# A change to a kernel

A Trainium2 kernel in raw Bass. Each change is traced through the code before it is run; then its result is given, and at the end why.

## The inputs

From the reference program:

~~~python
kernel_name = 'mk_seq_preln_d1_jaxref_r8_98e748'
_drawn_inputs = setup_inputs
def setup_inputs(seed: int=0):
    np.random.seed(seed)
    _w = jnp.asarray
    def _L0_attn_setup():
        import jax, jax.numpy as jnp
        import numpy as np
        FEATS = 128
        HEAD = 16
        HEAD_DIM = FEATS // HEAD
        EPS = 1e-12
        def _l2norm(t):
            n = jnp.sqrt(jnp.sum(t * t, axis=-1, keepdims=True))
            return t / jnp.maximum(n, EPS)
        key = jax.random.key(seed)
        ks = jax.random.split(key, 10)
        s = 0.02
        inp = {'x': jax.random.normal(ks[0], (4, 256, FEATS), dtype=jnp.float32), 'Wq': jax.random.normal(ks[1], (FEATS, FEATS), dtype=jnp.float32) * s, 'bq': jnp.zeros((FEATS,), dtype=jnp.float32), 'Wk': jax.random.normal(ks[2], (FEATS, FEATS), dtype=jnp.float32) * s, 'bk': jnp.zeros((FEATS,), dtype=jnp.float32), 'Wv': jax.random.normal(ks[3], (FEATS, FEATS), dtype=jnp.float32) * s, 'bv': jnp.zeros((FEATS,), dtype=jnp.float32), 'Wo': jax.random.normal(ks[4], (FEATS, FEATS), dtype=jnp.float32) * s, 'bo': jnp.zeros((FEATS,), dtype=jnp.float32), 'm': jnp.full((HEAD,), 0.5, dtype=jnp.float32)}
        return inp
    _L0_attn_in = _L0_attn_setup()
    def _L0_ffn_setup():
        import jax, jax.numpy as jnp
        import numpy as np
        B, S, H, E, K = (4, 256, 128, 8, 2)
        F = 4 * H
        key = jax.random.key(seed)
        ks = jax.random.split(key, 6)
        s_h = 1.0 / np.sqrt(H)
        s_f = 1.0 / np.sqrt(F)
        return {'x': jax.random.normal(ks[0], (B, S, H), dtype=jnp.float32), 'Wg': jax.random.uniform(ks[1], (E, H), minval=-s_h, maxval=s_h, dtype=jnp.float32), 'w1': jax.random.uniform(ks[2], (E, H, F), minval=-s_h, maxval=s_h, dtype=jnp.float32), 'b1': jax.random.uniform(ks[3], (E, F), minval=-s_h, maxval=s_h, dtype=jnp.float32), 'w2': jax.random.uniform(ks[4], (E, F, H), minval=-s_f, maxval=s_f, dtype=jnp.float32), 'b2': jax.random.uniform(ks[5], (E, H), minval=-s_f, maxval=s_f, dtype=jnp.float32)}
    _L0_ffn_in = _L0_ffn_setup()
    _d = {'L0_attn_x': _L0_attn_in['x'], 'L0_attn_Wq': _L0_attn_in['Wq'], 'L0_attn_bq': _L0_attn_in['bq'], 'L0_attn_Wk': _L0_attn_in['Wk'], 'L0_attn_bk': _L0_attn_in['bk'], 'L0_attn_Wv': _L0_attn_in['Wv'], 'L0_attn_bv': _L0_attn_in['bv'], 'L0_attn_Wo': _L0_attn_in['Wo'], 'L0_attn_bo': _L0_attn_in['bo'], 'L0_attn_m': _L0_attn_in['m'], 'L0_ffn_Wg': _L0_ffn_in['Wg'], 'L0_ffn_w1': _L0_ffn_in['w1'], 'L0_ffn_b1': _L0_ffn_in['b1'], 'L0_ffn_w2': _L0_ffn_in['w2'], 'L0_ffn_b2': _L0_ffn_in['b2']}
    _x0 = _d['L0_attn_x']
    _d['L0_attn_x'] = jax.random.normal(jax.random.fold_in(jax.random.key(seed), 1), (16, 256, 128), dtype=_x0.dtype)
    del _x0
    return _d
def setup_inputs(seed=0):
    import zlib
    import numpy as np
    out = dict(_drawn_inputs(seed))
    spreads = {'L0_attn_bq': (0.0, 0.597),
     'L0_attn_bk': (0.0, 0.298),
     'L0_attn_bv': (0.0, 0.297),
     'L0_attn_bo': (0.0, 0.1),
     'L0_attn_m': (0.5, 0.6)}
    factors = {'L0_attn_Wk': 3.393, 'L0_attn_Wv': 3.557, 'L0_ffn_b1': 8.0, 'L0_ffn_b2': 6.768}
    for name, (base, spread) in spreads.items():
        noise = np.random.default_rng([zlib.crc32(name.encode()), seed]).standard_normal(out[name].shape)
        drawn = base * np.exp(spread * noise) if base else spread * noise
        out[name] = jnp.asarray(drawn.astype(out[name].dtype))
    for name, factor in factors.items():
        out[name] = (out[name] * factor).astype(out[name].dtype)
    return out
~~~

## The kernel

This version passes the check below. Parts that the changes do not touch are left out, as marked.

~~~python
from contextlib import ExitStack
import numpy as np
import concourse.bass as bass
from concourse import mybir
P = 128
F32 = mybir.dt.float32
F32R = mybir.dt.float32r
BF16 = mybir.dt.bfloat16
I32 = mybir.dt.int32
ALU = mybir.AluOpType
ACT = mybir.ActivationFunctionType
AX = mybir.AxisListType.X
LN_EPS = 1e-5
L2_EPS = 1e-12
def moe_block(nc, x, Wq, bq, Wk, bk, Wv, bv, Wo, bo, m, Wg, w1, b1, w2, b2, out, xs, ys):
    NB, S, D = x.shape
    HEADS = m.shape[0]
    HD = D // HEADS
    E, _, F = w1.shape
    FC = F // P
    K = 2
    T = NB * S
    NT = T // P
    G = 4
    NG = NT // G
    BG = G * P // S
    TB = S // P
    R = 2
    SLOT = R * P
    REGION = T + SLOT
    ROW = D + 1
    NS = K * T // SLOT + E - 1
    ESH = (E - 1).bit_length()
    U = 8
    NR = (NS + 1) // U
    V = 11
    NREST = NS - E
    SENT_OUT = K * T
    AHEAD = 3
    EARLY = NG - 3
    SCATTERED = 16 * G * K
    CHUNKS = [(0, 1), (1, 2), (2, NG // 2), (NG // 2, NG)]
# ... lines 43 to 46 left out
    with ExitStack() as ctx:
        def sb(name, shape, dt=F32):
            return ctx.enter_context(nc.sbuf_tensor(name, shape, dt))
        def pb(name, shape, dt=F32):
            return ctx.enter_context(nc.psum_tensor(name, shape, dt))
        def sem(name):
            return ctx.enter_context(nc.semaphore(name))
# ... lines 54 to 61 left out
        bob = sb("bob", [1, D + E])
# ... lines 63 to 69 left out
        b1s = sb("b1s", [E * FC, P])
        b1c = sb("b1c", [P, E * FC])
        mcol = sb("mcol", [P, 1])
        ident = sb("ident", [P, P])
        headmask = sb("headmask", [P, P])
        negmean = sb("negmean", [P, P])
        onerow = sb("onerow", [1, P])
        tri = sb("tri", [P, P], BF16)
        ones = sb("ones", [P, P], BF16)
        eps = sb("eps", [P, 1])
        warm = sb("warm", [P, 2])
        enum = sb("enum", [P, G, K, E])
        enumi = sb("enumi", [P, G, K, E], I32)
        regbase = sb("regbase", [P, G, E])
        regbasei = sb("regbasei", [P, G, E], I32)
        dest = sb("dest", [P, NT, K], I32)
        sidx = sb("sidx", [1, NREST])
        sidxi = sb("sidxi", [1, NREST], I32)
# ... lines 88 to 117 left out
        bestall = sb("bestall", [P, NT, E])
        bidx = sb("bidx", [P, G, E], mybir.dt.uint32)
        sel = sb("sel", [P, 2, G, K, E])
        mask = sb("mask", [P, NG, G, E], BF16)
        pos = sb("pos", [P, G, E])
        spos = sb("spos", [P, G, K, E])
        slot = sb("slot", [P, 2, G, K], I32)
        cnt = sb("cnt", [1, E])
        cnti = sb("cnti", [1, E], I32)
# ... lines 127 to 136 left out
        least = sb("least", [1, 2])
        go = sb("go", [1, 2], I32)
        RING = 7 * P
# ... lines 140 to 146 left out
        ptab = sb("ptab", [1, E], I32)
# ... lines 148 to 151 left out
        xt = [ring[:, j * R * ROW:(j + 1) * R * ROW].rearrange("p (a f) -> p a f", a=R) for j in range(V)]
        xTh = sb("xTh", [P, 2, SLOT], F32R)
        xTl = sb("xTl", [P, 2, SLOT], F32R)
        hThl = sb("hThl", [P, 2, 2, FC, SLOT], F32R)
        hTh, hTl = hThl[:, 0], hThl[:, 1]
        hT = w1s[:].rearrange("p e f -> p (e f)")[:, 0:2 * FC * SLOT].rearrange("p (q c t) -> p q c t", q=2, c=FC)
        stage = sb("stage", [P, 2, 2, F], F32R)
# ... lines 159 to 170 left out
        psQ = pb("psQ", [P, 512])
        psKV = pb("psKV", [P, 512])
        psG = pb("psG", [P, 512])
        psO = pb("psO", [P, 1024])
        psXK, psMT = psKV[:, 0:BG * D], psKV[:, BG * D:2 * BG * D]
        psGM = psG[:, 0:BG * (D + E)].rearrange("p (b f) -> p b f", b=BG)
        psPos = psG[:, 320:320 + G * E].rearrange("p (g e) -> p g e", g=G)
        psCnt = psQ[0:1, 64:64 + E]
        psUX = psG[:, 352:352 + G * E].rearrange("p (g e) -> p g e", g=G)
        psO4 = psO[:].rearrange("p (a q) -> p a q", a=2)[:, :, 0:2 * (D + E)].rearrange("p a (b f) -> p a b f", b=2)
        psXT = [psX[:, 0:SLOT], psO[:, 512:512 + SLOT]]
# ... lines 182 to 196 left out
        s_w = sem("s_w")
        s_ws = sem("s_ws")
        s_bo = sem("s_bo")
        s_w2h = sem("s_w2h")
        s_w2l = sem("s_w2l")
        s_st1 = sem("s_st1")
        s_half1 = sem("s_half1")
# ... lines 204 to 239 left out
        s_mask = sem("s_mask")
        s_row = sem("s_row")
        s_psW = sem("s_psW")
        s_b1 = sem("s_b1")
# ... lines 244 to 247 left out
        s_pos = sem("s_pos")
        s_sp = sem("s_sp")
        s_slot = sem("s_slot")
        s_scat = [sem(f"s_scat{i}") for i in range(2)]
        s_go = sem("s_go")
        s_cnt = sem("s_cnt")
        s_tb = sem("s_tb")
        s_ptab = sem("s_ptab")
        s_tab = sem("s_tab")
# ... lines 257 to 281 left out
        def after(eng, s, v):
            if not isinstance(v, int) or v > 0:
                eng.wait_ge(s, v)
        STEPS = range(-2, NG + 4)
        XSTEPS = [c[0] for c in CHUNKS]
        def group(g):
            return 0 <= g < NG
        def chunk(g):
            return [g in range(*c) for c in CHUNKS].index(True)
        def experts(eng, i):
            v = eng.value_load(epack[0:1, i:i + 1], min_val=0, max_val=E ** U - 1)
            return {i * U + j: (v >> (j * ESH)) & (E - 1) for j in range(U) if i * U + j < NS}
        def tiles_of(t, g):
            return t[:, bass.ds(g * G, G)]
        @block.sync
        def _(sp):
            def vector(v):
                return v.rearrange("(a f) -> a f", a=1)
# ... lines 300 to 314 left out
            for c in (2, 3):
                at = slice(CHUNKS[c][0] * BG, CHUNKS[c][1] * BG)
                sp.dma_start(xin_v[:, at], x_v[:, at]).then_inc(s_xin[c], 16)
            sp.dma_start(b1s[:], b1.rearrange("e (c p) -> (e c) p", p=P)).then_inc(s_wb, 16)
            sp.dma_start(w1s[:], w1.rearrange("e d f -> d e f")).then_inc(s_wb, 16)
            sp.dma_start(w2s[:].rearrange("p e (c d) -> p e c d", c=FC),
                         w2.rearrange("e (c p) d -> p e c d", p=P)).then_inc(s_w2, 16)
            sp.dma_start(b2bc[:], b2.partition_broadcast(P)).then_inc(s_b2, 16)
            for p in range(2):
                sp.wait_ge(s_scat[p], (EARLY + 1 - p) // 2 * SCATTERED)
            sp.wait_ge(s_go, 4)
            arrived = [sp.value_load(go[0:1, p:p + 1], min_val=(EARLY + 1 - p) // 2 * SCATTERED, max_val=NG // 2 * SCATTERED)
                       for p in range(2)]
            sp.wait_ge(s_x2, EARLY + 1)
            sp.wait_ge(s_xn, EARLY + 1)
            for p in range(2):
                sp.wait_ge(s_scat[p], arrived[p])
            def load(s, r):
                v = s % V
                after(sp, s_back[v], 16 * R * (s // V))
                sp.dma_start(xt[v], xs[bass.ds(r, SLOT), :].rearrange("(p a) f -> p a f", a=R)).then_inc(s_xt[v], 16)
            for s in range(E):
                load(s, s * REGION)
            sp.wait_ge(s_pad, 16 * 2 * R)
            sp.wait_ge(s_ptab, 1)
            for e in range(E):
                r = sp.value_load(ptab[0:1, e:e + 1], min_val=0, max_val=E * REGION - SLOT)
                sp.dma_start(xs[bass.ds(r, SLOT), :], xs[E * REGION:E * REGION + SLOT, :]).then_inc(s_pad2, 16)
            def region_row(s):
                return sp.value_load(rtab[0:1, s - E:s - E + 1], min_val=0, max_val=E * REGION)
            def weights(s):
                e = sp.value_load(etab[0:1, s - E:s - E + 1], min_val=0, max_val=E - 1)
                sp.wait_ge(s_psH, 2 * (s - 1))
                sp.dma_start(stage_v[:, s % 2:s % 2 + 1], w1hl_v[:, bass.ds(e, 1), :, :]).then_inc(s_stage[s % 2], 16)
# ... lines 349 to 370 left out
        def _(pool):
            pool.memset(ident[:], 0.0)
            pool.memset(negmean[:], -1.0 / D)
            pool.memset(onerow[:], 1.0 / D)
            pool.memset(eps[:], LN_EPS)
            pool.memset(headmask[:], 1.0)
            pool.memset(tri[:], 1.0)
            pool.memset(padrow[:], 0.0)
# ... lines 379 to 390 left out
            pool.affine_select(out=hm, in_=hm, compare_op=ALU.is_ge, fill=0.0, base=0,
                               pattern=[[-HD, HEADS], [0, HD]], channel_multiplier=1).then_inc(s_const, 1)
            pool.wait_ge(s_const, 1)
            pool.affine_select(out=hm, in_=hm, compare_op=ALU.is_ge, fill=0.0, base=HD - 1,
                               pattern=[[HD, HEADS], [0, HD]], channel_multiplier=-1).then_inc(s_const, 1)
            pool.iota(padrow[:, D:ROW].bitcast(I32), pattern=[[0, 1]], base=SENT_OUT,
                      channel_multiplier=0).then_inc(s_zero, 1)
            pool.iota(enumi[:], pattern=[[0, G], [0, K], [1, E]], base=0, channel_multiplier=0)
            pool.iota(regbasei[:], pattern=[[0, G], [REGION, E]], base=0, channel_multiplier=0)
            pool.iota(dest[:], pattern=[[K * S, NB], [K, TB], [1, K]], base=0,
                      channel_multiplier=K * TB)
            pool.iota(sidxi[:], pattern=[[1, NREST]], base=0, channel_multiplier=0).then_inc(s_iota, 1)
            xs_bound = pool.to_reg(E * REGION - 1)
            ys_bound = pool.to_reg(K * T - 1)
# ... lines 405 to 425 left out
        def _(pe):
            def centred(dst, src, bias):
                mm = pe.matmul(dst, negmean[:], src, start=True, stop=bias is None)
                if bias is not None:
                    mm = pe.matmul(dst, onerow[:], bias, start=False, stop=True)
                return mm
# ... lines 432 to 446 left out
            def turn_x(g):
                if group(g):
                    after(pe, s_qT, g - 1)
                    if g == 0:
                        pe.wait_ge(s_ws, 2)
                    pe.wait_ge(s_xn, g + 1)
                    for j in range(G):
                        mm = pe.transpose(psX[:, j * P:(j + 1) * P], xn[:, g % 2, j, :], ident[:])
                    mm.then_inc(s_psX, 1)
            def project(g):
                if group(g):
                    pe.wait_ge(s_xnT, g + 1)
                    if g == 0:
                        pe.wait_ge(s_w, 3)
                    after(pe, s_qk, g)
                    for j in range(G):
                        mm = pe.matmul(psQK[:, j * 2 * D:(j + 1) * 2 * D], xnT[:, j, :], wqk[:], start=True, stop=True)
                    mm.then_inc(s_psQK, 1)
            def share_of_x(g):
                if group(g):
                    pe.wait_ge(s_xnT, g + 1)
                    after(pe, s_gm, g)
                    after(pe, s_pos, g - 1)
                    for j in range(G):
                        mm = pe.matmul(psUX[:, j, :], xnT[:, j, :], wgT[:], start=True, stop=True)
                    mm.then_inc(s_psU, 1)
            def keys_of_x(g):
                if group(g):
                    pe.wait_ge(s_qk, g + 1)
                    after(pe, s_mt, g)
                    for b in range(BG):
                        for t in range(TB):
                            mm = pe.matmul(psXK[:, b * D:(b + 1) * D], xn[:, g % 2, b * TB + t, :],
                                           qk[:, g % 2, b * TB + t, D:2 * D], start=t == 0, stop=t == TB - 1)
                    mm.then_inc(s_psXK, 1)
            def turn_q(g):
                if group(g):
                    pe.wait_ge(s_qk, g + 1)
                    after(pe, s_qT, g)
                    pe.wait_ge(s_xnT, min(g + 2, NG))
                    for j in range(G):
                        mm = pe.transpose(psX[:, j * P:(j + 1) * P], qk[:, g % 2, j, 0:D], ident[:])
                    mm.then_inc(s_psQ, 1)
            def values(g):
                if group(g):
                    pe.wait_ge(s_xk, g + 1)
                    pe.matmul(psMT, wv[:], xk[:], start=True, stop=True).then_inc(s_psMT, 1)
            def out_weights(g):
                if group(g):
                    pe.wait_ge(s_mt, g + 1)
                    pe.wait_ge(s_ux, g + 1)
                    for b in range(BG):
                        mm = pe.matmul(psGM[:, b, :], mt[:, b * D:(b + 1) * D], wog[:], start=True, stop=True)
                    mm.then_inc(s_psGM, 1)
            def attend(g):
                if group(g):
                    after(pe, s_x2, g)
                    if g == 0:
                        pe.wait_ge(s_ws, 4)
                    for a in range(G // 2):
                        pe.matmul(psO4[:, a], onerow[:], bob[:].unsqueeze(1).to_broadcast([1, 2, D + E]),
                                  start=True, stop=False)
                    pe.wait_ge(s_qT, g + 1)
                    pe.wait_ge(s_gm, g + 1)
                    for j in range(G):
                        mm = pe.matmul(psO4[:, j // 2, j % 2, :], qT[:, j, :], gm[:, j // TB, :], start=False, stop=j % 2 == 1)
                    mm.then_inc(s_psO, 1)
            def places(g):
                if group(g):
                    if g == EARLY:
                        pe.wait_ge(s_b1, 1)
                        counts(0, g)
                    after(pe, s_pos, g)
                    pe.wait_ge(s_gm, min(g + 2, NG))
                    for h in range(g):
                        for j in range(G):
                            pe.matmul(psPos, ones[:], mask[:, h, j:j + 1, :].to_broadcast([P, G, E]),
                                      start=h == 0 and j == 0, stop=False)
                    if g == NG - 1:
                        pe.wait_ge(s_go, 1)
                        counts(0, g)
                    pe.wait_ge(s_mask, g + 1)
                    pe.matmul(psPos, tri[:], mask[:, g], start=g == 0, stop=False)
                    for j in range(G - 1):
                        mm = pe.matmul(psPos[:, j + 1:G, :], ones[:], mask[:, g, j:j + 1, :].to_broadcast([P, G - 1 - j, E]),
                                       start=False, stop=j == G - 2)
                    mm.then_inc(s_psPos, 1)
            def counts(lo, hi):
                for h in range(lo, hi):
                    for j in range(G):
                        mm = pe.matmul(psCnt, ones[:, 0:1], mask[:, h, j, :], start=h == 0 and j == 0,
                                       stop=j == G - 1 and (h == NG - 1 or h == EARLY - 1 and hi == EARLY))
                return mm
            def turn_b1():
                pe.wait_ge(s_wb, 16 * 2)
                pe.transpose(psQ[:, 0:E * FC], b1s[:], ident[0:E * FC, 0:E * FC]).then_inc(s_psW, 1)
            def count():
                counts(NG - 1, NG).then_inc(s_cnt, 1)
            def warm_up():
                pe.wait_ge(s_qT, NG)
                for _ in range(12):
                    pe.matmul(psX[:], ones[:], ones[:].unsqueeze(1).to_broadcast([P, G, P]), start=True, stop=True)
            for n in STEPS:
                if n == 2:
                    turn_b1()
                out_weights(n - 1)
                turn_x(n + 1)
                if n - 2 == NG - 1:
                    warm_up()
                places(n - 2)
                if n - 2 == NG - 1:
                    count()
                attend(n - 1)
                share_of_x(n)
                keys_of_x(n)
                project(n + 1)
                turn_q(n)
                values(n)
            pe.wait_ge(s_x2, NG)
            pe.wait_ge(s_b1, 1)
            def turn_in(s):
                q, v = s % 2, s % V
                pe.wait_ge(s_xt[v], (s // V + 1) * 16)
                after(pe, s_xTl, s - 1)
                for a in range(R):
                    mm = pe.transpose(psXT[q][:, a * P:(a + 1) * P], xt[v][:, a, 0:D], ident[:])
                mm.then_inc(s_psXT, 1)
            def up(s):
                q = s % 2
                if s == 1:
                    pe.wait_ge(s_tb, 1)
                if s < E:
                    pe.wait_ge(s_w1l, s + 1)
# ... lines 580 to 625 left out
        def _(act):
# ... lines 627 to 629 left out
            act.wait_ge(s_eb, 3)
            act.activation(mcol[:], mcol[:], ACT.Exp, scale=-float(np.log(S))).then_inc(s_eb, 1)
            def rows(g):
                if group(g):
                    after(act, s_scat[g % 2], g // 2 * SCATTERED)
                    act.wait_ge(s_shift2, g + 1)
                    for j in range(G):
                        t = g * G + j
                        a = act.activation(row[:, g % 2, j, :, 0:D], x2[:, t:t + 1, :].to_broadcast([P, K, D]),
                                           ACT.Identity, bias=shift2[:, t:t + 1], scale=rstd2[:, t:t + 1])
                    a.then_inc(s_row, 1)
            def turned_x(g):
                if group(g):
                    act.wait_ge(s_psX, g + 1)
                    after(act, s_psU, g)
                    act.copy(xnT[:], psX[:].rearrange("p (g t) -> p g t", g=G)).then_inc(s_xnT, 1)
            def deviation_of_x(c):
                at = slice(CHUNKS[c][0] * G, CHUNKS[c][1] * G)
                act.wait_ge(s_var1, c + 1)
                act.activation(std1[:, at], var1[:, at], ACT.Sqrt, bias=eps[:, 0:1], scale=1.0 / D).then_inc(s_std1, 1)
            def deviation_of_x2(g):
                if group(g):
                    act.wait_ge(s_var2, g + 1)
                    act.activation(std2[:], var2[:], ACT.Sqrt, bias=eps[:, 0:1], scale=1.0 / D).then_inc(s_std2, 1)
            def squares(g):
                if group(g):
                    act.wait_ge(s_psQK, g + 1)
                    after(act, s_n2r, g)
                    act.activation(sq[:].rearrange("p a d -> p (a d)"), psQK[:], ACT.Square).then_inc(s_sq, 1)
            def keys(g):
                if group(g):
                    act.wait_ge(s_psXK, g + 1)
                    act.copy(xk[:], psXK).then_inc(s_xk, 1)
            def normalised(g):
                if group(g):
                    act.wait_ge(s_shift1, chunk(g) + 1)
                    for j in range(G):
                        t = g * G + j
                        a = act.activation(xn[:, g % 2, j, :], xin[:, t, :], ACT.Identity,
                                           bias=shift1[:, t:t + 1], scale=rstd1[:, t:t + 1])
                    a.then_inc(s_xn, 1)
            def turned_q(g):
                if group(g):
                    act.wait_ge(s_psQ, g + 1)
                    act.copy(qT[:], psX[:].rearrange("p (g t) -> p g t", g=G)).then_inc(s_qT, 1)
            def norms(g):
                if group(g):
                    act.wait_ge(s_n2, g + 1)
                    act.activation(nrm[:], n2[:], ACT.Sqrt).then_inc(s_nrm, 1)
            def out_weights(g):
                if group(g):
                    act.wait_ge(s_psGM, g + 1)
                    act.copy(gm[:], psGM).then_inc(s_gm, 1)
            def high_w1(e):
                if 0 <= e < E:
                    act.wait_ge(s_wb, 16 * 2)
                    act.copy(w1hl[:, e, 0, :], w1s[:, e, :]).then_inc(s_w1h, 1)
            def high_w2(e):
                if 0 <= e < E:
                    act.wait_ge(s_w2, 16)
                    act.copy(w2p[:, e, :, 0, :], w2s[:, e, :].rearrange("p (c d) -> p c d", c=FC)).then_inc(s_w2h, 1)
            for n in STEPS:
                out_weights(n - 2)
                rows(n - 3)
                turned_x(n)
                keys(n - 1)
                high_w2(n - 2)
# ... lines 697 to 712 left out
            def turned_in(s):
                act.wait_ge(s_psXT, s + 1)
                after(act, s_psH, 2 * (s - 1))
                act.copy(xTh[:, s % 2, :], psXT[s % 2]).then_inc(s_xTh, 1)
# ... lines 717 to 726 left out
            def high(s):
                q = s % 2
                after(act, s_psY, s - 1)
                for i in range(2):
                    act.wait_ge(s_h, 2 * s + i + 1)
                    act.copy(hTh[:, q, 2 * i:2 * i + 2, :], hT[:, q, 2 * i:2 * i + 2, :]).then_inc(s_hTh, 1)
# ... lines 733 to 756 left out
        def _(dve):
# ... lines 758 to 766 left out
            def weights():
                dve.wait_ge(s_pw, 1)
                dve.tensor_copy(wgT[:], psQ[:, 0:E]).then_inc(s_ws, 1)
                dve.wait_ge(s_pw, 2)
                dve.tensor_copy(woT[:], psX[:, 0:D]).then_inc(s_ws, 1)
                dve.wait_ge(s_pw, 3)
                dve.tensor_tensor(wqk[:], psQK[:, 0:2 * D], wqk[:], ALU.add).then_inc(s_w, 1)
                dve.wait_ge(s_pw, 4)
                dve.tensor_tensor(wv[:], psO[:, 0:D], wv[:], ALU.add).then_inc(s_w, 1)
                dve.wait_ge(s_pw, 5)
                dve.tensor_tensor(wgT[:], psG[:, 0:E], wgT[:], ALU.add).then_inc(s_w, 1)
                dve.wait_ge(s_pw, 6)
                dve.wait_ge(s_bo, 32)
                dve.tensor_copy(wog[:, D:D + E], psKV[:, 0:E]).then_inc(s_ws, 1)
                dve.tensor_scalar(bob[0:1, 0:D], bob[0:1, 0:D], float(D), None, ALU.mult)
                dve.tensor_scalar(bob[0:1, D:D + E], psKV[0:1, E:2 * E], float(D), None, ALU.mult).then_inc(s_ws, 1)
                dve.wait_ge(s_eb, 4)
                dve.wait_ge(s_const, 2)
                dve.tensor_scalar(headmask[:], headmask[:], mcol[:, 0:1], None, ALU.mult).then_inc(s_cf, 1)
                dve.wait_ge(s_cf, 2)
                dve.wait_ge(s_ws, 4)
            def stats_of_x(c):
                lo, hi = CHUNKS[c][0] * G, CHUNKS[c][1] * G
                dve.wait_ge(s_xin[c], 16)
                for t in range(lo, hi):
                    b = dve.bn_stats(stats1[:, t, :], xin[:, t, :])
                b.then_inc(s_st1, 1)
# ... lines 794 to 803 left out
            def shift_of_x(c):
                at = slice(CHUNKS[c][0] * G, CHUNKS[c][1] * G)
                dve.wait_ge(s_std1, c + 1)
                dve.reciprocal(rstd1[:, at], std1[:, at]).then_inc(s_rstd1, 1)
                dve.scalar_tensor_tensor(out=mms1[:, at], in0=sv1[:, at, 0], scalar=0.5, in1=std1[:, at],
                                         op0=ALU.mult, op1=ALU.subtract).then_inc(s_rstd1, 1)
                dve.wait_ge(s_rstd1, 2 * c + 2)
                dve.scalar_tensor_tensor(out=shift1[:, at], in0=mms1[:, at], scalar=-1.0, in1=rstd1[:, at],
                                         op0=ALU.mult, op1=ALU.mult).then_inc(s_shift1, 1)
            def stats_of_x2(g):
                if group(g):
                    dve.wait_ge(s_x2, g + 1)
                    for j in range(G):
                        b = dve.bn_stats(stats2[:, j, :], tiles_of(x2, g)[:, j, :])
                    b.then_inc(s_st2, 1)
            def moments(g):
                if group(g):
                    dve.wait_ge(s_st2, g + 1)
                    dve.tensor_tensor(sv2[:], stats2[:, :, 1:3], stats2[:, :, 4:6], ALU.add)
                    dve.tensor_tensor(md2[:], stats2[:, :, 1], stats2[:, :, 4], ALU.subtract).then_inc(s_half2, 1)
            def squared(g):
                if group(g):
                    dve.wait_ge(s_half2, 2 * g + 1)
                    dve.tensor_tensor(md2[:], md2[:], md2[:], ALU.mult).then_inc(s_half2, 1)
            def variance(g):
                if group(g):
                    dve.wait_ge(s_half2, 2 * g + 2)
                    dve.scalar_tensor_tensor(out=var2[:], in0=md2[:], scalar=D / 4.0, in1=sv2[:, :, 1],
                                             op0=ALU.mult, op1=ALU.add).then_inc(s_var2, 1)
            def scale_and_shift(g):
                if group(g):
                    dve.wait_ge(s_std2, g + 1)
                    dve.reciprocal(tiles_of(rstd2, g), std2[:]).then_inc(s_rstd2, 1)
                    dve.wait_ge(s_rstd2, g + 1)
                    dve.scalar_tensor_tensor(out=tiles_of(shift2, g), in0=sv2[:, :, 0], scalar=-0.5, in1=tiles_of(rstd2, g),
                                             op0=ALU.mult, op1=ALU.mult).then_inc(s_shift2, 1)
            def sums_of_squares(g):
                if group(g):
                    dve.wait_ge(s_sq, g + 1)
                    dve.tensor_reduce(n2[:], sq[:], AX, ALU.add).then_inc(s_n2r, 1)
            def bounded(g):
                if group(g):
                    dve.wait_ge(s_n2r, g + 1)
                    dve.tensor_scalar(n2[:], n2[:], L2_EPS * L2_EPS, None, ALU.max).then_inc(s_n2, 1)
            def inverse_norms(g):
                if group(g):
                    dve.wait_ge(s_nrm, g + 1)
                    dve.reciprocal(rn[:], nrm[:]).then_inc(s_rn, 1)
            def unit_qk(g):
                if group(g):
                    dve.wait_ge(s_rn, g + 1)
                    dve.tensor_tensor(qk[:, g % 2].rearrange("p g (h d) -> p (g h) d", d=HD),
                                      psQK[:].rearrange("p (a d) -> p a d", d=HD),
                                      rn[:].unsqueeze(2).to_broadcast([P, G * 2 * HEADS, HD]), ALU.mult).then_inc(s_qk, 1)
            def heads(g):
                if group(g):
                    dve.wait_ge(s_psMT, g + 1)
                    dve.tensor_tensor(mt[:].rearrange("p (b f) -> p b f", b=BG),
                                      psMT.rearrange("p (b f) -> p b f", b=BG),
                                      headmask[:].unsqueeze(1).to_broadcast([P, BG, D]), ALU.mult).then_inc(s_mt, 1)
            def share_of_x(g):
                if group(g):
                    dve.wait_ge(s_psU, g + 1)
                    dve.tensor_tensor(tiles_of(uxall, g), psUX, tiles_of(std1, g).unsqueeze(2).to_broadcast([P, G, E]),
                                      ALU.mult).then_inc(s_ux, 1)
# ... lines 869 to 877 left out
            def largest(g):
                if group(g):
                    dve.wait_ge(s_u, g + 1)
                    for j in range(G):
                        b = dve.max(tiles_of(bestall, g)[:, j, :], u[:, j, :])
                    b.then_inc(s_best, 1)
            def where_largest(g):
                if group(g):
                    dve.wait_ge(s_best, g + 1)
                    for j in range(G):
                        b = dve.max_index(bidx[:, j, :], tiles_of(bestall, g)[:, j, :], u[:, j, :])
                    b.then_inc(s_bidx, 1)
            def chosen(g):
                if group(g):
                    dve.wait_ge(s_bidx, g + 1)
                    dve.tensor_tensor(sel[:, g % 2], enum[:], bidx[:, :, 0:K].unsqueeze(3).to_broadcast([P, G, K, E]),
                                      ALU.is_equal).then_inc(s_sel, 1)
            def either(g):
                if group(g):
                    dve.wait_ge(s_sel, g + 1)
                    dve.tensor_tensor(mask[:, g], sel[:, g % 2, :, 0, :], sel[:, g % 2, :, 1, :], ALU.add).then_inc(s_mask, 1)
            def places(g):
                if group(g):
                    dve.wait_ge(s_psPos, g + 1)
                    if g == EARLY:
                        dve.tensor_reduce(least[0:1, 0:1], psCnt, AX, ALU.min).then_inc(s_go, 1)
                    dve.tensor_tensor(pos[:], psPos, regbase[:], ALU.add).then_inc(s_pos, 1)
                    dve.wait_ge(s_pos, g + 1)
                    dve.tensor_tensor(spos[:], sel[:, g % 2], pos[:].unsqueeze(2).to_broadcast([P, G, K, E]),
                                      ALU.mult).then_inc(s_sp, 1)
                    dve.wait_ge(s_sp, g + 1)
                    after(dve, s_scat[g % 2], g // 2 * SCATTERED)
                    with nc.allow_low_precision(reason="row numbers below 2**24, summed in float32"):
                        dve.tensor_reduce(slot[:, g % 2], spos[:], AX, ALU.add)
                    dve.tensor_copy(row[:, g % 2, :, :, D:ROW].bitcast(I32).rearrange("p g k a -> p g (k a)"),
                                    dest[:, g * G:(g + 1) * G, :]).then_inc(s_slot, 1)
                    if g == EARLY:
                        dve.wait_ge(s_go, 1)
                        dve.tensor_scalar(least[0:1, 1:2], least[0:1, 0:1], float(SLOT), float(SCATTERED),
                                          ALU.is_lt, ALU.mult).then_inc(s_go, 1)
                        dve.wait_ge(s_go, 2)
                        for p in range(2):
                            landed = (EARLY + 1 - p) // 2
                            dve.tensor_scalar(go[0:1, p:p + 1], least[0:1, 1:2], float(NG // 2 - landed),
                                              float(landed * SCATTERED), ALU.mult, ALU.add).then_inc(s_go, 1)
            def turned_b1():
                dve.wait_ge(s_psW, 1)
                dve.tensor_copy(b1c[:], psQ[:, 0:E * FC]).then_inc(s_b1, 1)
            def low_w1(e):
                if 0 <= e < E:
                    dve.wait_ge(s_w1h, e + 1)
                    dve.tensor_tensor(w1hl[:, e, 1, :], w1s[:, e, :], w1hl[:, e, 0, :].bitcast(F32),
                                      ALU.subtract).then_inc(s_w1l, 1)
            def low_w2(e):
                if 0 <= e < E:
                    dve.wait_ge(s_w2h, e + 1)
                    dve.tensor_tensor(w2p[:, e, :, 1, :], w2s[:, e, :].rearrange("p (c d) -> p c d", c=FC),
                                      w2p[:, e, :, 0, :].bitcast(F32), ALU.subtract).then_inc(s_w2l, 1)
            def counted():
                dve.wait_ge(s_cnt, 1)
                dve.scalar_tensor_tensor(out=ptab[:], in0=psCnt, scalar=float(SLOT), in1=regbase[0:1, 0, :],
                                         op0=ALU.max, op1=ALU.add).then_inc(s_ptab, 1)
                dve.tensor_scalar(cnti[:], psCnt, float(SLOT - 1), None, ALU.add).then_inc(s_tb, 1)
                dve.wait_ge(s_tb, 1)
                dve.tensor_scalar(tilesi[:], cnti[:], SLOT.bit_length() - 1, None, ALU.logical_shift_right).then_inc(s_tb, 1)
            def further_tiles():
                dve.wait_ge(s_tb, 2)
                dve.tensor_scalar(tiles[:], tilesi[:], -1.0, 0.0, ALU.add, ALU.max).then_inc(s_tb, 1)
                dve.wait_ge(s_tb, 3)
                dve.tensor_tensor_scan(tend[:], onee[:], tiles[:], 0.0, ALU.mult, ALU.add)
                dve.tensor_scalar(tinc[:], tiles[:], -float(SLOT), float(REGION), ALU.mult, ALU.add).then_inc(s_tb, 1)
            def experts_passed():
                dve.wait_ge(s_tb, 4)
                dve.tensor_tensor(past[:], sidx[:].unsqueeze(2).to_broadcast([1, NREST, E]),
                                  tend[:].unsqueeze(1).to_broadcast([1, NREST, E]), ALU.is_ge).then_inc(s_tb, 1)
            def passed_rows():
                dve.wait_ge(s_tb, 5)
                dve.tensor_reduce(esum[:], past[:], AX, ALU.add)
                dve.tensor_tensor(pinc[:], past[:], tinc[:].unsqueeze(1).to_broadcast([1, NREST, E]),
                                  ALU.mult).then_inc(s_tb, 1)
            def expert_digits():
                dve.wait_ge(s_tb, 6)
                dve.tensor_scalar(etabf[0:1, E:NS], esum[:], float(E - 1), None, ALU.min)
                dve.tensor_reduce(rsum[:], pinc[:], AX, ALU.add).then_inc(s_tb, 1)
# ... lines 962 to 972 left out
            def log_gates():
                dve.tensor_tensor(dlog[:], bestall[:], bestall[:, :, 0:1].to_broadcast([P, NT, E]),
                                  ALU.subtract).then_inc(s_dt, 1)
                dve.wait_ge(s_dt, 1)
                dve.tensor_tensor(dlog[:], dlog[:], rstd2[:].unsqueeze(2).to_broadcast([P, NT, E]),
                                  ALU.mult).then_inc(s_dlog, 1)
            for n in STEPS:
# ... lines 980 to 997 left out
                largest(n - 1)
                stats_of_x2(n - 1)
                moments(n - 1)
                if n == 2:
                    turned_b1()
                squared(n - 1)
                low_w2(n - 2)
                variance(n - 1)
# ... lines 1006 to 1010 left out
            def turned_in(s):
                dve.wait_ge(s_xTh, s + 1)
                dve.tensor_tensor(xTl[:, s % 2, :], psXT[s % 2], xTh[:, s % 2, :].bitcast(F32),
                                  ALU.subtract).then_inc(s_xTl, 1)
            def low(s):
                q = s % 2
                for i in range(2):
                    dve.wait_ge(s_hTh, 2 * s + i + 1)
                    dve.tensor_tensor(hTl[:, q, 2 * i:2 * i + 2, :], hT[:, q, 2 * i:2 * i + 2, :],
                                      hTh[:, q, 2 * i:2 * i + 2, :].bitcast(F32), ALU.subtract).then_inc(s_hTl, 1)
            def result(s, e):
                v = s % V
                both = psY[s % 2].rearrange("p (a d) -> p a d", a=R)
                dve.wait_ge(s_psY, s + 1)
                after(dve, s_back[v], 16 * R * (s // V))
                dve.tensor_tensor(y[v], both[:, :, D:2 * D], b2bc[:, bass.ds(e, 1), :].to_broadcast([P, R, D]),
                                  ALU.add).then_inc(s_yl, 1)
            def result_high(s):
                both = psY[s % 2].rearrange("p (a d) -> p a d", a=R)
                dve.wait_ge(s_yl, s + 1)
                dve.tensor_tensor(y[s % V], both[:, :, 0:D], y[s % V], ALU.add).then_inc(s_y, 1)
            counted()
            dve.wait_ge(s_b2, 16)
            turned_in(0)
            turned_in(1)
# ... lines 1036 to 1066 left out
            def summed(b):
                dve.wait_ge(s_o0, b + 1)
                dve.wait_ge(s_o1, b + 1)
                o = x2[:, b * TB:(b + 1) * TB, :]
                dve.tensor_tensor(o, o, yback[b][:, :, 1, :], ALU.add).then_inc(s_o, 1)
# ... lines 1072 to 1081 left out
NAMES = ["x", "Wq", "bq", "Wk", "bk", "Wv", "bv", "Wo", "bo", "m"]
FFN = ["Wg", "w1", "b1", "w2", "b2"]
def kernel(**inputs):
# ... lines 1085 to 1088 left out
    for name in [f"L0_attn_{n}" for n in NAMES] + [f"L0_ffn_{n}" for n in FFN]:
        a = np.ascontiguousarray(inputs[name])
        arrays[f"in_{name}"] = a
        args.append(nc.dram_tensor(f"in_{name}", a.shape, mybir.dt.from_np(a.dtype), kind="ExternalInput").ap())
    nb, s, d = inputs["L0_attn_x"].shape
    e = inputs["L0_ffn_w1"].shape[0]
    args.append(nc.dram_tensor("out", (nb, s, d), F32, kind="ExternalOutput").ap())
    args.append(nc.dram_tensor("xs", (e * (nb * s + 2 * P) + 2 * P, d + 1), F32).ap())
    args.append(nc.dram_tensor("ys", (2 * nb * s, d), F32).ap())
# ... lines 1098 to 1101 left out
~~~

## The check

Each version is built for the chip and then run in the instruction-level simulator with its race detector on. The run must end, and the outputs must be finite and agree with the reference within bounds. A version can fail by a data race, a semaphore race, a deadlock, NaN or inf, wrong values, a read of memory that it has not written, or a refusal by the build. The simulator fills memory that was never written with NaN and refuses most reads of bytes that still belong to an earlier tile.

## Change 1, to the kernel above

~~~diff
--- before.py
+++ after.py
@@ -80,8 +80,9 @@
         warm = sb("warm", [P, 2])
         enum = sb("enum", [P, G, K, E])
         enumi = sb("enumi", [P, G, K, E], I32)
-        regbase = sb("regbase", [P, G, E])
-        regbasei = sb("regbasei", [P, G, E], I32)
+        regbase = sb("regbase", [1, E])
+        regbasei = sb("regbasei", [1, E], I32)
+        regrow = sb("regrow", [1, E])
         dest = sb("dest", [P, NT, K], I32)
         sidx = sb("sidx", [1, NREST])
         sidxi = sb("sidxi", [1, NREST], I32)
@@ -118,7 +119,8 @@
         bestall = sb("bestall", [P, NT, E])
         bidx = sb("bidx", [P, G, E], mybir.dt.uint32)
         sel = sb("sel", [P, 2, G, K, E])
-        mask = sb("mask", [P, NG, G, E], BF16)
+        mask = sb("mask", [P, 2, G, E], BF16)
+        base = sb("base", [P, 2, E])
         pos = sb("pos", [P, G, E])
         spos = sb("spos", [P, G, K, E])
         slot = sb("slot", [P, 2, G, K], I32)
@@ -152,6 +154,8 @@
         xt = [ring[:, j * R * ROW:(j + 1) * R * ROW].rearrange("p (a f) -> p a f", a=R) for j in range(V)]
         xTh = sb("xTh", [P, 2, SLOT], F32R)
         xTl = sb("xTl", [P, 2, SLOT], F32R)
+        oner = xTh[0:1, 0, 0:P]
+        bor = xTl[0:1].rearrange("p a b -> p (a b)")[:, 0:2 * (D + E)].rearrange("p (h f) -> p h f", h=2)
         hThl = sb("hThl", [P, 2, 2, FC, SLOT], F32R)
         hTh, hTl = hThl[:, 0], hThl[:, 1]
         hT = w1s[:].rearrange("p e f -> p (e f)")[:, 0:2 * FC * SLOT].rearrange("p (q c t) -> p q c t", q=2, c=FC)
@@ -175,7 +179,7 @@
         psXK, psMT = psKV[:, 0:BG * D], psKV[:, BG * D:2 * BG * D]
         psGM = psG[:, 0:BG * (D + E)].rearrange("p (b f) -> p b f", b=BG)
         psPos = psG[:, 320:320 + G * E].rearrange("p (g e) -> p g e", g=G)
-        psCnt = psQ[0:1, 64:64 + E]
+        psTot = psQ[:, 0:E]
         psUX = psG[:, 352:352 + G * E].rearrange("p (g e) -> p g e", g=G)
         psO4 = psO[:].rearrange("p (a q) -> p a q", a=2)[:, :, 0:2 * (D + E)].rearrange("p a (b f) -> p a b f", b=2)
         psXT = [psX[:, 0:SLOT], psO[:, 512:512 + SLOT]]
@@ -197,6 +201,7 @@
         s_w = sem("s_w")
         s_ws = sem("s_ws")
         s_bo = sem("s_bo")
+        s_bob = sem("s_bob")
         s_w2h = sem("s_w2h")
         s_w2l = sem("s_w2l")
         s_st1 = sem("s_st1")
@@ -250,7 +255,8 @@
         s_slot = sem("s_slot")
         s_scat = [sem(f"s_scat{i}") for i in range(2)]
         s_go = sem("s_go")
-        s_cnt = sem("s_cnt")
+        s_psTot = sem("s_psTot")
+        s_base = sem("s_base")
         s_tb = sem("s_tb")
         s_ptab = sem("s_ptab")
         s_tab = sem("s_tab")
@@ -322,7 +328,7 @@
             sp.dma_start(b2bc[:], b2.partition_broadcast(P)).then_inc(s_b2, 16)
             for p in range(2):
                 sp.wait_ge(s_scat[p], (EARLY + 1 - p) // 2 * SCATTERED)
-            sp.wait_ge(s_go, 4)
+            sp.wait_ge(s_go, 5)
             arrived = [sp.value_load(go[0:1, p:p + 1], min_val=(EARLY + 1 - p) // 2 * SCATTERED, max_val=NG // 2 * SCATTERED)
                        for p in range(2)]
             sp.wait_ge(s_x2, EARLY + 1)
@@ -396,7 +402,7 @@
             pool.iota(padrow[:, D:ROW].bitcast(I32), pattern=[[0, 1]], base=SENT_OUT,
                       channel_multiplier=0).then_inc(s_zero, 1)
             pool.iota(enumi[:], pattern=[[0, G], [0, K], [1, E]], base=0, channel_multiplier=0)
-            pool.iota(regbasei[:], pattern=[[0, G], [REGION, E]], base=0, channel_multiplier=0)
+            pool.iota(regbasei[:], pattern=[[REGION, E]], base=0, channel_multiplier=0)
             pool.iota(dest[:], pattern=[[K * S, NB], [K, TB], [1, K]], base=0,
                       channel_multiplier=K * TB)
             pool.iota(sidxi[:], pattern=[[1, NREST]], base=0, channel_multiplier=0).then_inc(s_iota, 1)
@@ -504,8 +510,9 @@
                     if g == 0:
                         pe.wait_ge(s_ws, 4)
                     for a in range(G // 2):
-                        pe.matmul(psO4[:, a], onerow[:], bob[:].unsqueeze(1).to_broadcast([1, 2, D + E]),
-                                  start=True, stop=False)
+                        for h in range(2):
+                            pe.matmul(psO4[:, a], oner, bor[:, h:h + 1, :].to_broadcast([1, 2, D + E]),
+                                      start=h == 0, stop=False)
                     pe.wait_ge(s_qT, g + 1)
                     pe.wait_ge(s_gm, g + 1)
                     for j in range(G):
@@ -513,55 +520,41 @@
                     mm.then_inc(s_psO, 1)
             def places(g):
                 if group(g):
-                    if g == EARLY:
-                        pe.wait_ge(s_b1, 1)
-                        counts(0, g)
                     after(pe, s_pos, g)
                     pe.wait_ge(s_gm, min(g + 2, NG))
-                    for h in range(g):
-                        for j in range(G):
-                            pe.matmul(psPos, ones[:], mask[:, h, j:j + 1, :].to_broadcast([P, G, E]),
-                                      start=h == 0 and j == 0, stop=False)
-                    if g == NG - 1:
-                        pe.wait_ge(s_go, 1)
-                        counts(0, g)
                     pe.wait_ge(s_mask, g + 1)
-                    pe.matmul(psPos, tri[:], mask[:, g], start=g == 0, stop=False)
+                    pe.matmul(psPos, tri[:], mask[:, g % 2], start=True, stop=False)
                     for j in range(G - 1):
-                        mm = pe.matmul(psPos[:, j + 1:G, :], ones[:], mask[:, g, j:j + 1, :].to_broadcast([P, G - 1 - j, E]),
+                        mm = pe.matmul(psPos[:, j + 1:G, :], ones[:], mask[:, g % 2, j:j + 1, :].to_broadcast([P, G - 1 - j, E]),
                                        start=False, stop=j == G - 2)
                     mm.then_inc(s_psPos, 1)
-            def counts(lo, hi):
-                for h in range(lo, hi):
+                    pe.wait_ge(s_base, g + 1)
                     for j in range(G):
-                        mm = pe.matmul(psCnt, ones[:, 0:1], mask[:, h, j, :], start=h == 0 and j == 0,
-                                       stop=j == G - 1 and (h == NG - 1 or h == EARLY - 1 and hi == EARLY))
-                return mm
+                        mm = pe.matmul(psTot, ones[:], mask[:, g % 2, j, :], start=False, stop=j == G - 1)
+                    mm.then_inc(s_psTot, 1)
             def turn_b1():
                 pe.wait_ge(s_wb, 16 * 2)
-                pe.transpose(psQ[:, 0:E * FC], b1s[:], ident[0:E * FC, 0:E * FC]).then_inc(s_psW, 1)
-            def count():
-                counts(NG - 1, NG).then_inc(s_cnt, 1)
+                pe.transpose(psKV[:, 0:E * FC], b1s[:], ident[0:E * FC, 0:E * FC]).then_inc(s_psW, 1)
             def warm_up():
                 pe.wait_ge(s_qT, NG)
                 for _ in range(12):
                     pe.matmul(psX[:], ones[:], ones[:].unsqueeze(1).to_broadcast([P, G, P]), start=True, stop=True)
             for n in STEPS:
-                if n == 2:
-                    turn_b1()
                 out_weights(n - 1)
                 turn_x(n + 1)
                 if n - 2 == NG - 1:
                     warm_up()
+                    turn_b1()
                 places(n - 2)
-                if n - 2 == NG - 1:
-                    count()
                 attend(n - 1)
                 share_of_x(n)
                 keys_of_x(n)
                 project(n + 1)
                 turn_q(n)
                 values(n)
+                if n == 0:
+                    pe.wait_ge(s_ws, 4)
+                    pe.matmul(psTot, onerow[:], regrow[:], start=True, stop=True).then_inc(s_psTot, 1)
             pe.wait_ge(s_x2, NG)
             pe.wait_ge(s_b1, 1)
             def turn_in(s):
@@ -638,6 +631,11 @@
                         a = act.activation(row[:, g % 2, j, :, 0:D], x2[:, t:t + 1, :].to_broadcast([P, K, D]),
                                            ACT.Identity, bias=shift2[:, t:t + 1], scale=rstd2[:, t:t + 1])
                     a.then_inc(s_row, 1)
+            def region_ends(g):
+                if group(g):
+                    act.wait_ge(s_psTot, g + 1)
+                    after(act, s_pos, g - 1)
+                    act.copy(base[:, g % 2, :], psTot).then_inc(s_base, 1)
             def turned_x(g):
                 if group(g):
                     act.wait_ge(s_psX, g + 1)
@@ -689,6 +687,7 @@
                     act.wait_ge(s_w2, 16)
                     act.copy(w2p[:, e, :, 0, :], w2s[:, e, :].rearrange("p (c d) -> p c d", c=FC)).then_inc(s_w2h, 1)
             for n in STEPS:
+                region_ends(n - 2)
                 out_weights(n - 2)
                 rows(n - 3)
                 turned_x(n)
@@ -778,8 +777,13 @@
                 dve.wait_ge(s_pw, 6)
                 dve.wait_ge(s_bo, 32)
                 dve.tensor_copy(wog[:, D:D + E], psKV[:, 0:E]).then_inc(s_ws, 1)
-                dve.tensor_scalar(bob[0:1, 0:D], bob[0:1, 0:D], float(D), None, ALU.mult)
-                dve.tensor_scalar(bob[0:1, D:D + E], psKV[0:1, E:2 * E], float(D), None, ALU.mult).then_inc(s_ws, 1)
+                dve.tensor_copy(bob[0:1, D:D + E], psKV[0:1, E:2 * E]).then_inc(s_bob, 1)
+                dve.tensor_scalar(oner, onerow[:], float(D), None, ALU.mult)
+                dve.tensor_scalar(regrow[:], regbase[:], float(D), None, ALU.mult)
+                dve.wait_ge(s_bob, 1)
+                dve.tensor_copy(bor[:, 0, :], bob[:]).then_inc(s_bob, 1)
+                dve.wait_ge(s_bob, 2)
+                dve.tensor_tensor(bor[:, 1, :], bob[:], bor[:, 0, :].bitcast(F32), ALU.subtract).then_inc(s_ws, 1)
                 dve.wait_ge(s_eb, 4)
                 dve.wait_ge(s_const, 2)
                 dve.tensor_scalar(headmask[:], headmask[:], mcol[:, 0:1], None, ALU.mult).then_inc(s_cf, 1)
@@ -895,13 +899,14 @@
             def either(g):
                 if group(g):
                     dve.wait_ge(s_sel, g + 1)
-                    dve.tensor_tensor(mask[:, g], sel[:, g % 2, :, 0, :], sel[:, g % 2, :, 1, :], ALU.add).then_inc(s_mask, 1)
+                    dve.tensor_tensor(mask[:, g % 2], sel[:, g % 2, :, 0, :], sel[:, g % 2, :, 1, :], ALU.add).then_inc(s_mask, 1)
             def places(g):
                 if group(g):
+                    dve.wait_ge(s_base, g + 1)
                     dve.wait_ge(s_psPos, g + 1)
                     if g == EARLY:
-                        dve.tensor_reduce(least[0:1, 0:1], psCnt, AX, ALU.min).then_inc(s_go, 1)
-                    dve.tensor_tensor(pos[:], psPos, regbase[:], ALU.add).then_inc(s_pos, 1)
+                        dve.tensor_tensor(cnt[:], base[0:1, g % 2, :], regbase[:], ALU.subtract).then_inc(s_go, 1)
+                    dve.tensor_tensor(pos[:], psPos, base[:, g % 2:g % 2 + 1, :].to_broadcast([P, G, E]), ALU.add).then_inc(s_pos, 1)
                     dve.wait_ge(s_pos, g + 1)
                     dve.tensor_tensor(spos[:], sel[:, g % 2], pos[:].unsqueeze(2).to_broadcast([P, G, K, E]),
                                       ALU.mult).then_inc(s_sp, 1)
@@ -913,16 +918,18 @@
                                     dest[:, g * G:(g + 1) * G, :]).then_inc(s_slot, 1)
                     if g == EARLY:
                         dve.wait_ge(s_go, 1)
+                        dve.tensor_reduce(least[0:1, 0:1], cnt[:], AX, ALU.min).then_inc(s_go, 1)
+                        dve.wait_ge(s_go, 2)
                         dve.tensor_scalar(least[0:1, 1:2], least[0:1, 0:1], float(SLOT), float(SCATTERED),
                                           ALU.is_lt, ALU.mult).then_inc(s_go, 1)
-                        dve.wait_ge(s_go, 2)
+                        dve.wait_ge(s_go, 3)
                         for p in range(2):
                             landed = (EARLY + 1 - p) // 2
                             dve.tensor_scalar(go[0:1, p:p + 1], least[0:1, 1:2], float(NG // 2 - landed),
                                               float(landed * SCATTERED), ALU.mult, ALU.add).then_inc(s_go, 1)
             def turned_b1():
                 dve.wait_ge(s_psW, 1)
-                dve.tensor_copy(b1c[:], psQ[:, 0:E * FC]).then_inc(s_b1, 1)
+                dve.tensor_copy(b1c[:], psKV[:, 0:E * FC]).then_inc(s_b1, 1)
             def low_w1(e):
                 if 0 <= e < E:
                     dve.wait_ge(s_w1h, e + 1)
@@ -934,10 +941,11 @@
                     dve.tensor_tensor(w2p[:, e, :, 1, :], w2s[:, e, :].rearrange("p (c d) -> p c d", c=FC),
                                       w2p[:, e, :, 0, :].bitcast(F32), ALU.subtract).then_inc(s_w2l, 1)
             def counted():
-                dve.wait_ge(s_cnt, 1)
-                dve.scalar_tensor_tensor(out=ptab[:], in0=psCnt, scalar=float(SLOT), in1=regbase[0:1, 0, :],
-                                         op0=ALU.max, op1=ALU.add).then_inc(s_ptab, 1)
-                dve.tensor_scalar(cnti[:], psCnt, float(SLOT - 1), None, ALU.add).then_inc(s_tb, 1)
+                dve.wait_ge(s_psTot, NG + 1)
+                dve.scalar_tensor_tensor(out=ptab[:], in0=regbase[:], scalar=float(SLOT), in1=psTot[0:1],
+                                         op0=ALU.add, op1=ALU.max).then_inc(s_ptab, 1)
+                dve.scalar_tensor_tensor(out=cnti[:], in0=psTot[0:1], scalar=float(SLOT - 1), in1=regbase[:],
+                                         op0=ALU.add, op1=ALU.subtract).then_inc(s_tb, 1)
                 dve.wait_ge(s_tb, 1)
                 dve.tensor_scalar(tilesi[:], cnti[:], SLOT.bit_length() - 1, None, ALU.logical_shift_right).then_inc(s_tb, 1)
             def further_tiles():
@@ -998,8 +1006,6 @@
                 largest(n - 1)
                 stats_of_x2(n - 1)
                 moments(n - 1)
-                if n == 2:
-                    turned_b1()
                 squared(n - 1)
                 low_w2(n - 2)
                 variance(n - 1)
@@ -1029,6 +1035,7 @@
                 both = psY[s % 2].rearrange("p (a d) -> p a d", a=R)
                 dve.wait_ge(s_yl, s + 1)
                 dve.tensor_tensor(y[s % V], both[:, :, 0:D], y[s % V], ALU.add).then_inc(s_y, 1)
+            turned_b1()
             counted()
             dve.wait_ge(s_b2, 16)
             turned_in(0)
~~~

### Trace

1. The diff, hunk by hunk:
- `regbase`, `regbasei` become `[1, E]`. `regrow` is new.
- `mask` becomes a ring of 2, and `base` `[P, 2, E]` is new.
- `oner`/`bor` are views of partition 0 of `xTh`/`xTl`.
- `psTot = psQ[:, 0:E]` replaces `psCnt`.
- Semaphores `s_bob`, `s_psTot`, `s_base` arrive and `s_cnt` goes.
- SP waits `s_go` 5 instead of 4. The region iota shrinks.
- PE `attend` uses two F32R bias matmuls per half of `psO`.
- PE `places` drops the history loop and adds the `psTot` accumulation behind `s_base`.
- `turn_b1` moves to `psKV` and to step NG+1. A seed matmul of `psTot` comes at n == 0.
- ACT gains `region_ends(n - 2)` at the head of each step.
- - DVE changes are in `weights`, `either`, `places`, `counted`, and the source and place of `turned_b1`.

2. Constants. T = 16·256 = 4096, NT = 32, NG = 8, EARLY = 5, E = 8, REGION = 4352. STEPS is -2..11.

3. Does `regrow` hold exact values? It is `regbase * 128`, at most 7·4352·128 = 3,899,392, below 2^24. `onerow` is 1/128, so the product restores 4352·e exactly. The cast that fills `regbase` is in left-out lines. `regrow` is computed after `dve.wait_ge(s_pw, 6)`. The seed matmul waits `s_ws` 4, incremented by a later DVE instruction than the one writing `regrow`. No fault shows in the printed lines.

4. Are `oner` and `bor` legal and alive? `xTh[0:1, 0, 0:P]` is [1,128]. `bor` takes 272 of the 512 columns as [1,2,136]. The DVE writes both as F32R. `bob[D:]` is ordered by `s_bob` 1, `bor[:,0]` by `s_bob` 2, and `bor[:,1]` raises `s_ws` to 4, for which `attend(0)` waits. The overwriting `turned_in(0)` on ACT needs `s_psXT`, issued after `pe.wait_ge(s_x2, NG)`, so the last `attend` is over. The value is 1·(high + low) where it was (1/D)·(D·bob), so the meaning is unchanged.

5. Does another `start=True` clear the bits of `psTot` in bank `psQ`? The seed is `start=True` at n = 0 and later matmuls are `start=False`. The Trainium skill's page "PSUM — Partial Sum Buffer" says the last-matmul flag has no effect and that adding goes by the written bits, so a group continued after `stop` still adds. `turn_b1` was the printed `psQ` writer inside the loop, and it moved to `psKV`. The sum stands as far as printed lines reach.

6. Is `psKV` free for `turn_b1` at n = 9? The last `psMT` read is `heads(7)`, giving `s_mt` 8. PE `out_weights(7)` at n = 8 waits for that. The last `psXK` read gives `s_xk` 8, for which `values(7)` waits. Both precede n = 9 on the PE queue. `turned_b1` after the DVE loop meets `s_psW` 1, and PE waits `s_b1` only after its own loop.

7. Mask ring: can `either(g)` overwrite `mask[g % 2]` while PE still reads group g-2? `attend(g)` is on PE step g+1, after `places(g-1)` of that step, and matmuls complete in program order. The logits of g come from `psO` (the lines in `attended` are left out), and `largest(g)` waits `s_u`. With that dependency, the readers of g-2 are done.

8. Base ring. `region_ends(g)` waits `s_pos` g-1, and `pos(g-2)` raises it to exactly g-1. The `cnt` read at EARLY sits ahead of `pos(5)` on the FIFO DVE queue. The reuse is ordered.

9. `s_go` count: the `cnt` subtraction 1, `least` minimum 2, the product 3, then two writes of `go` 4 and 5. SP waits 5, so the constant agrees.

10. `s_psTot` count. The seed gives 1, `places(0)` gives 2, `places(h)` gives h+2, and the last gives 9. `counted` waits NG + 1 = 9. `region_ends(g)` waits g+1, so group g needs `places(g-1)` finished on PE.

11. Can that wait always be met? What does PE `places(g-1)` itself need? The retained line is `pe.wait_ge(s_gm, min(g + 2, NG))`. For group 0 that is `s_gm >= 2`. `s_gm` is raised by ACT `out_weights(g)`: `act.copy(gm[:], psGM).then_inc(s_gm, 1)`, called as `out_weights(n - 2)`. Group 0 comes at ACT n = 2 and group 1 at n = 3.

12. Run by hand.
- ACT n = 2: `region_ends(0)` waits `s_psTot >= 1`, met by the seed at the end of PE n = 0. `base[0]` is written, `s_base` = 1. `out_weights(0)` makes `s_gm` = 1.
- PE n = 2: `out_weights(1)` raises `s_psGM` to 2 once `s_mt` and `s_ux` reach 2. `turn_x(3)` follows. `places(0)` then stops at `s_gm >= 2`.
- ACT n = 3: the first call is `region_ends(1)`, with `act.wait_ge(s_psTot, 2)`. The second is `out_weights(1)`, which would make `s_gm` = 2.

The value `s_psTot` = 2 comes only from the end of `places(0)`, behind `s_gm >= 2`. The value `s_gm` = 2 comes only from the ACT copy queued behind the wait on `s_psTot` = 2.

13. Is there a way out? The ACT stream runs in order, so `out_weights(1)` cannot pass the wait. The seed supplies only one `s_psTot` increment and is issued once, at n = 0. No printed instruction other than that ACT copy increments `s_gm`. The old kernel met the same `s_gm` wait because ACT's step n = 3 then began with `out_weights(1)`, needing only `psGM(1)` from earlier in PE n = 2. The new first call closes the cycle.

14. Does anything fail earlier? At n = 0 PE's wait for `s_ws` 4 needs `s_pw` 6, `s_bo` 32 and DVE `weights`. `project(0)` already waited at n = -1 for `s_w` 3 from the same function, so it is on its way. The DVE order inside a step is left out. DVE `places(0)` waits for `s_psPos` 1, which never comes, so DVE stalls too and adds no release.

15. Weighing. The F32R bias, the `psTot` sum, both rings and the moved `turn_b1` hold in the printed lines. The cycle between ACT `region_ends(1)` and PE `places(0)` depends on no timing and arises at the second group on every schedule. The forecast is that the run stops with ACT waiting for `s_psTot` 2 and PE waiting for `s_gm` 2, a deadlock, before any output is written.

Verdict before the run: it deadlocks (chance of passing: 3 in 100).

### Result

The version deadlocked.

~~~text
DeadlockException: Deadlock detected!
simulate(): machine quiescent with 16 timeline(s) still parked — deadlock:
  Core 0: PE waits for ACT, ACT waits for PE.
  Core 0: PE is stuck at I-1631 (EventSemaphore, just before kernel.py:526): s_g
~~~

## Trying a fix

Step 12 found this cycle. I-1631 stands just before line 526, the `psPos` matmul with `tri`; the cut `s_g` fits `s_gm`, the wait two lines above. ACT must raise `s_gm` before awaiting `s_psTot`; after `keys(n - 1)`, that wait follows one already behind the same PE `places`.

~~~diff
--- before.py
+++ after.py
@@ -688,9 +688,9 @@
                     act.copy(w2p[:, e, :, 0, :], w2s[:, e, :].rearrange("p (c d) -> p c d", c=FC)).then_inc(s_w2h, 1)
             for n in STEPS:
-                region_ends(n - 2)
                 out_weights(n - 2)
                 rows(n - 3)
                 turned_x(n)
                 keys(n - 1)
+                region_ends(n - 2)
                 high_w2(n - 2)
                 high_w1(n - 1)
~~~

At ACT n = 3, `out_weights(1)` raises `s_gm` to 2, so `places(0)` can finish and `region_ends(1)` gets `s_psTot` 2. The last call, `region_ends(7)`, now follows `rows(6)`, whose scatter and shift belong to earlier groups. All counts stay as they were. The remaining risk is a fault hidden until now: the `psTot` group continued after its `stop`, or an order in left-out lines. Passing is likely. Chance of passing: 82 in 100.

The patched version stopped with an error in the simulator.

~~~text
RuntimeError: I-1637: start=False matmul into psQ outside an open accumulation group in that PSUM bank (none started, already stopped, or the data belongs to another group): missing start=True?
~~~

### A second try, on top of the first

The first fault is gone: PE is past the `s_gm` wait, and an error it hid now shows. The message names a `start=False` matmul into `psQ` outside an open group. The seed at n == 0 has `start=True, stop=True`, so the group is closed when `places(0)` adds to `psTot` with `start=False`. `stop=j == G - 1` closes it again for each later group. Step 5 argued from the chip's bits; the check also requires an open group. Each `places(g)` can open its own group carrying the earlier total. `base[:, g % 2, :]` holds it on all partitions, already awaited, and `ident` copies it unchanged. Leaving the group open instead would make ACT read unfinished sums. The printed `psO4` and `psPos` groups open and close properly.

~~~diff
--- before.py
+++ after.py
@@ -530,4 +530,5 @@
                     mm.then_inc(s_psPos, 1)
                     pe.wait_ge(s_base, g + 1)
+                    pe.matmul(psTot, ident[:], base[:, g % 2, :], start=True, stop=False)
                     for j in range(G):
                         mm = pe.matmul(psTot, ones[:], mask[:, g % 2, j, :], start=False, stop=j == G - 1)
~~~

Each group is now one start, four additions and one stop. `s_base` orders the new write after ACT's read of `psTot`. `region_ends(g + 2)` overwrites that half of `base` only after `s_psTot` reaches g + 3, past the new read. Integers below 2^24 pass through the identity exactly, and the counts stay. Left-out lines that use `psQ`, or a later fault still hidden, are the remaining risk; passing is likely. Chance of passing: 83 in 100.

The patched version passed the check.

The runs confirm that ACT and PE no longer block each other and that the restarted sum gives right values; no chip ran the patched version, the first edit did not pass alone, and the second was not run alone. The deadlock is cured, but the count no longer accumulates in `psTot` across groups, and `region_ends` now queues behind `rows`, `turned_x` and `keys`. "follows one already behind the same PE `places`" fails at n = 9, where `keys(8)` does nothing.

## Why change 1 failed

Two rules decide the case. The first comes from the code: one in-order stream per engine, and a single producer for each count. The Trainium skill's overview gives each engine its own instruction stream, joined only by semaphores, so a chip would hang as well (not run).

The second rule is the simulator's, shown by the first try's run: a `start=False` matmul like those of `psTot` needs a group still open in its bank. On a chip the adding goes by the written bits and the stop flag has no effect, as the Trainium skill's page on PSUM states, so the closed seed would still have been added to, unless left-out lines clear its bits. The second try therefore only meets the check's rule; the edit that a chip would need is the first. Before the change, the printed count groups began with `start=True` and stopped at their last matmul.

The trace in hindsight. The forecast of a deadlock was right. Steps 11 to 13 decided it, by finding the one producer of the value 2 of `s_gm` and of `s_psTot`, each behind the other's wait. The counts hold on recounting: `s_psTot` ends at 1 + 8 = 9, `s_go` at 5, and both cyclic waits are for 2.

Step 5's reading of the chip's bits holds, but its conclusion that the sum stands, repeated in step 15, does not hold under the check: the run of the first try refused the first `psTot` matmul of `places(0)`. The deadlock had hidden this. Step 5 also names `turn_b1` as the printed `psQ` writer inside the loop; `counts` wrote `psQ` there too, through `psCnt`, and the diff removes it. The passing run keeps the scaled seed of step 3, the F32R bias of step 4 and the mask ring of step 7.

Steps 3, 5, 7 and 14 leaned partly on left-out lines: the cast into `regbase`, other `psQ` writers, `attended`, and the DVE order inside a step.

To carry over. When a new semaphore wait is added to an engine's stream, list the increments queued behind it on that engine, and check that the wait's producer needs none of them, directly or through another engine, with real counts for the first and last groups. Where a PSUM sum runs across steps, this simulator also requires that each `start=False` matmul, written as here, finds its group still open.
